# A change to a kernel

A Trainium2 kernel in raw Bass. Each change is traced through the code before it is run; then its result is given, and at the end why.

## The inputs

The reference program's inputs, by name, type and shape:

~~~text
L0_attn_x: float32 [4, 1024, 256]
L0_attn_Wc_down: float32 [256, 128]
L0_attn_Wq_up: float32 [128, 256]
L0_attn_Wkv_up: float32 [128, 32]
L0_attn_Wc_proj: float32 [256, 256]
L0_ffn_centroids: float32 [8, 256]
L0_ffn_ln_g: float32 [8, 256]
L0_ffn_ln_b: float32 [8, 256]
L0_ffn_W1: float32 [8, 256, 1024]
L0_ffn_b1: float32 [8, 1024]
L0_ffn_W2: float32 [8, 1024, 256]
L0_ffn_b2: float32 [8, 256]
~~~

## The kernel

This version passes the check below. Parts that the changes do not touch are left out, as marked.

~~~python
from contextlib import ExitStack
import concourse.bass as bass
import concourse.mybir as mybir
F32 = mybir.dt.float32
BF16 = mybir.dt.bfloat16
I32 = mybir.dt.int32
U32 = mybir.dt.uint32
ALU = mybir.AluOpType
ACT = mybir.ActivationFunctionType
AX = mybir.AxisListType.X
ds = bass.ds
P = 128
B, T, D = 4, 1024, 256
NTOK = B * T
NT = NTOK // P
TB = T // P
NH, HD = 16, 16
LAT = D // 2
GH = 4
NG = NH // GH
NQ = 512
QC = T // NQ
DC = D // P
EPS = 1e-5
SCALE = 1.0 / HD ** 0.5
LOWEST = -3.0e38
E, F = 8, 1024
FC = F // P
NPAR = 2 * DC + FC
NS = NT + E - 1
QPART = (0, 0, 0, 1, 1, 2)
KPART = (0, 1, 2, 0, 1, 0)
NR = len(QPART) * HD
KR = NR + 3
NB = B * NG
LATE = E - 2
QT = 4
RX = 4
OBT = 8
STEPS = [(c, j, max(0, j - c * (NQ // P)) * P) for c in range(QC) for j in range((c + 1) * (NQ // P))]
DIAG = [s for s, (c, j, off) in enumerate(STEPS) if j >= c * (NQ // P)]
LAST = len(STEPS) - 1
C0 = NQ // P - 1
PER = [max(1, NQ // (NQ - off) // 2 * 2) if NQ - off <= NQ // 2 else 1 for _, _, off in STEPS]
UNITS = [[tuple(range(h, h + per)) for h in range(0, GH, per)] for per in PER]
UNIT_AT = [sum(len(u) for u in UNITS[:s]) for s in range(len(STEPS) + 1)]
NU = UNIT_AT[-1]
RB = 4
RING = 4
STB = 3
SUMS = {0: (10,), 1: (11,), 3: (0,), 4: (1, 2), 5: (3,), 7: (4,), 8: (5,), 9: (6,), 10: (7,), 11: (8, 9)}
def unit_of(bank, s):
    w = NQ - STEPS[s][2]
    return bank[:, 0:PER[s] * w].rearrange("p (h q) -> p h q", h=PER[s])
BW = NQ // P
MS = GH * BW
def max_units(c):
    rows = [(h, i) for h in range(GH) for i in range(c * BW, (c + 1) * BW)]
    whole = [(h, i, k, NQ, (k + 1) * BW == i + 1) for h, i in rows for k in range((i + 1) // BW)]
    rests = [(h, i, (i + 1) // BW, (i + 1) % BW * P, True) for h, i in rows if (i + 1) % BW]
    pairs = []
    while rests:
        one = rests.pop(0)
        mate = next(k for k, two in enumerate(rests) if two[3] == NQ - one[3])
        pairs.append([one, rests.pop(mate)])
    return [[m] for m in whole] + pairs
SETS = [max_units(c) for c in range(QC)]
MAXES = SETS[0] + SETS[1]
NM = len(MAXES)
SET_FIRST = [0, len(SETS[0])]
SET_LAST = [len(SETS[0]) - 1, NM - 1]
M_STEPS = 4
FIRST = ("q00", "k", "q01", "q10", "q11")
FIRST_AT = {2: ("q00",), 3: ("k", "q01"), 4: ("q10", "q11")}
PIECES = {"q00": (0, 2), "q01": (0, 6), "k": (1, 3), "q10": (2, 2), "q11": (2, 6)}
ORDER = list(PIECES)
VALUES_AT = (1, 8)
KEYS_AT = (1, 9)
def piece_no(b, name):
    return (b - 1) * len(ORDER) + ORDER.index(name)
def rows_of(name):
    return 2 * QC * HD if name == "k" else P
LEAD = 38
EARLY = 22
MLAT = 5
def schedule():
    cols = [0.0]
    for n in range(NB):
        for s, (_, _, off) in enumerate(STEPS):
            for heads in UNITS[s]:
                cols.append(cols[-1] + len(heads) * (NQ - off) / NQ)
    c0 = cols[UNIT_AT[C0 + 1]]
    def reached(x):
        return EARLY + x * (c0 + LEAD - EARLY) / c0 if x < c0 else x + LEAD
    marks = []
    for r in range(NB):
        for n in range(NM):
            marks.append((NM * r + n, ("max", r, n)))
        for c in range(QC):
            marks.append((NM * r + SET_LAST[c] + MLAT + 0.5, ("m", r, c)))
    marks.append((SET_LAST[0] + 0.3, ("values", 0, None)))
    for b in range(1, B):
        for name, (g, s) in PIECES.items():
            marks.append((reached(cols[NU * (NG * (b - 1) + g) + UNIT_AT[s]]) + 0.2, ("piece", b, name)))
        g, s = VALUES_AT
        marks.append((reached(cols[NU * (NG * (b - 1) + g) + UNIT_AT[s]]) + 0.2, ("values", b, None)))
    marks.sort(key=lambda m: m[0])
    events = [e for _, e in marks]
    at = [sum(v < reached(x) for v, _ in marks) for x in cols]
    return events, at
EVENTS, EVENT_AT = schedule()
FOLD_AT = 6
DONE = []
for event in range(len(EVENTS)):
    if EVENTS[event][0] != "piece":
        DONE.append(event)
    if event and EVENTS[event - 1][0] == "piece":
        DONE.append(event - 1)
DONE_AT = [DONE.index(event) + 1 for event in range(len(EVENTS))]
def beyond(t, start):
    return not isinstance(t, int) or t > start
def inside(t, end):
    return not isinstance(t, int) or t < end
def past(eng, sem, n):
    if beyond(n, 0):
        eng.wait_ge(sem, n)
def alone(eng, spare):
    eng.sem_inc(spare, 1)
def build(nc, x, Wc_down, Wq_up, Wkv_up, Wc_proj, centroids, ln_g, ln_b, W1, b1, W2, b2, out):
    nc.disable_value_cache = True
    with ExitStack() as ctx:
        sb = lambda name, shape, dt=F32: ctx.enter_context(nc.sbuf_tensor(name, shape, dt))
        sem = lambda name: ctx.enter_context(nc.semaphore(name))
        x1_rows = nc.dram_tensor("x1_rows", (NTOK, D), F32, kind="Internal").ap()
        W1s = sb("W1s", [P, DC, E * F])
        ident = sb("ident", [P, P])
        identb = sb("identb", [P, P], BF16)
        eps = sb("eps", [P, 1])
        IDX = sb("IDX", [P, NS], I32)
        EX = sb("EX", [P, NS], I32)
# ... lines 141 to 145 left out
        Y = sb("Y", [P, NT * D])
        LT = sb("LT", [P, NTOK])
        LX = sb("LX", [P, NT, E])
# ... lines 149 to 152 left out
        PT = sb("PT", [P, NPAR, E])
# ... lines 154 to 156 left out
        G = thirds[0:E, 0:NPAR * P]
# ... lines 158 to 168 left out
def load_w2(sp, W2s, w2_v, w2_in, e):
    sp.dma_start(W2s[:, e, :].rearrange("p (c d) -> p c d", c=FC), w2_v[e]).then_inc(w2_in, 16)
def gather_first(pool, Y, x1_rows, IDX, first_x, t):
    pool.indirect_dma_start(out=Y[:, t * D:(t + 1) * D], out_offset=None, in_=x1_rows[:, :],
                            in_offset=bass.IndirectOffsetOnAxis(ap=IDX[:, t:t + 1], axis=0),
                            bounds_check=NTOK - 1, oob_is_err=False).then_inc(first_x[t], 16)
def rows_in(LT, k):
    return LT[:, k * QT * D:(k + 1) * QT * D].rearrange("p (i d) -> p i d", d=D)
def attention(nc, eps, eps2, spare, xv, Wc_down, Wq_up, Wkv_up, Wc_proj, centroids, ident, identb, Y, W1s, w1_v, w1_in,
# ... lines 178 to 180 left out
    with ExitStack() as ctx:
        sb = lambda name, shape, dt=F32: ctx.enter_context(nc.sbuf_tensor(name, shape, dt))
        sem = lambda name: ctx.enter_context(nc.semaphore(name))
        psum = lambda name, shape, dt=F32: ctx.enter_context(nc.psum_tensor(name, shape, dt))
# ... lines 185 to 187 left out
        Q = W2s[:, 0:4, :].rearrange("p e f -> p (e f)").bitcast(BF16)\
            .rearrange("p (g c h q) -> p g c h q", g=NG, c=QC, h=GH)
        room_kv = sb("room_kv", [P, 4 * NQ])
        K = [room_kv[:, k * T // 2:(k + 1) * T // 2].bitcast(BF16) for k in range(2)]
        V = [room_kv[:, T + k * 2 * TB * HD:T + (k + 1) * 2 * TB * HD].rearrange("p (j d u) -> p j d u", j=TB, u=2)
# ... lines 193 to 197 left out
        MP = [sb(f"MP{k}", [P, QC + 1, MS]) for k in range(2)]
        mx = sb("mx", [P, MS])
        mr = sb("mr", [P, 2, MS])
        NMX = [sb(f"NMX{c}", [P, 3, MS], BF16) for c in range(QC)]
        MT = [sb(f"MT{c}", [3 * MS, P], BF16) for c in range(QC)]
# ... lines 203 to 210 left out
        def parts(name):
            if name == "k":
                return [t[:, :] for t in (K1, K2, K3)]
            c = int(name[-1])
            return [t[:, int(name[1]), c * NQ:(c + 1) * NQ] for t in (T1, T2, T3)]
        def weights(name):
            half = 2 * int(name[1])
            return WqT[:, half:half + 2, :, :].rearrange("p g d h -> p (g d h)")
        def piece(pe, b, name, bank):
            if name == "k":
                for c in range(QC):
                    last = pe.matmul(bank[2 * c * HD:2 * (c + 1) * HD, :], Wkv[:, :],
                                     LT[:, b * T + c * NQ:b * T + (c + 1) * NQ], start=True, stop=True)
                return last
            c = int(name[-1])
            return pe.matmul(bank, weights(name), LT[:, b * T + c * NQ:b * T + (c + 1) * NQ], start=True, stop=True)
        def send_keys(sp, b, part):
            for r in range(len(KPART)):
                for c in range(QC):
                    if KPART[r] == part:
                        sp.dma_start(K[b % 2][r * HD:(r + 1) * HD, c * NQ:(c + 1) * NQ],
                                     (K1, K2, K3)[part][2 * c * HD:(2 * c + 1) * HD, :]).then_inc(k_in, 16)
        def send_queries(sp, g, part):
            half, quarter = divmod(g, 2)
            rows = slice(quarter * GH * HD, (quarter + 1) * GH * HD)
            for r in range(len(QPART)):
                for c in range(QC):
                    if QPART[r] == part:
                        sp.dma_start(Q[r * HD:(r + 1) * HD, g, c, :, :].rearrange("d h q -> d (h q)"),
                                     (T1, T2, T3)[part][rows, half, c * NQ:(c + 1) * NQ]).then_inc(q_in[g], 16)
        bank = psum("bank", [P, 8, NQ])
        W = QT * D
        X = Y
        XN = [W1s[:, 0, (2 + k) * F:(3 + k) * F].rearrange("p (i d) -> p i d", i=QT) for k in range(2)]
        XT = [W1s[:, c, e * F:(e + 1) * F].rearrange("p (c t) -> p c t", c=DC) for c, e in ((1, 2), (1, 3), (0, 5))]
        Wd = W1s[:, 0, 4 * F:4 * F + DC * LAT].rearrange("p (c n) -> p c n", c=DC)
        LC = W1s[:, 0, 4 * F + D:4 * F + D + NQ]
        Cn = W1s[0:E, 0, 4 * F + D + NQ:5 * F]
        SD = sb("SD", [P, NT])
        CT = sb("CT", [P, DC, 2 * HD])
# ... lines 251 to 287 left out
        HT = QT - 1
        def x_of(t, i):
            return X[:, t * W + i * D:t * W + (i + 1) * D]
        def normalise(eng, t, i):
            return eng.tensor_scalar(XN[t % 2][:, i, :], x_of(t, i), mv[t % 3][:, i, 0:1], rs[t % 3][:, i:i + 1],
                                     ALU.subtract, ALU.mult)
        def spot(name):
            i = FIRST.index(name)
            return i, room[i % 2][0:rows_of(name), :], left[i][0:rows_of(name), :]
# ... lines 297 to 305 left out
            def made(name, part):
                sp.wait_ge((first1, first2, first3)[part], FIRST.index(name) + 1)
# ... lines 308 to 329 left out
            def third(name):
                i, _, rest = spot(name)
                pool.wait_ge(first2, i + 1)
                pool.tensor_tensor(parts(name)[2], rest, parts(name)[1], ALU.subtract).then_inc(first3, 1)
# ... lines 334 to 350 left out
        def x_logits(dve, b):
            dve.wait_ge(lx_folded, b + 1)
            tiles = slice(b * TB, (b + 1) * TB)
            dve.tensor_tensor(LX[:, tiles, :].rearrange("p (h i) e -> p h i e", h=2),
                              lxp[b][:, 0:TB * E].rearrange("p (i h e) -> p h i e", i=QT, h=2),
                              SD[:, tiles].rearrange("p (h i) -> p h i", h=2).unsqueeze(3)
                              .broadcast_to([P, 2, QT, E]), ALU.mult).then_inc(lx_done, 1)
# ... lines 358 to 360 left out
            def statistics(t, k):
                dve.wait_ge(x_in[t], 16)
                for i in range(QT):
                    last = dve.bn_stats(st[k][:, i, :], x_of(t, i))
                last.then_inc(stats, 1)
                dve.wait_ge(stats, t + 1)
                past(dve, xn_dve, HT * (t - 2))
                past(dve, xn_pool, (QT - HT) * (t - 2))
                for i in range(QT):
                    last = dve.bn_aggr(mv[k][:, i, :], st[k][:, i, :])
                last.then_inc(aggr, 1)
            def inverse(t, k):
                dve.wait_ge(sd_ready, t + 1)
                past(dve, xn_pool, (QT - HT) * (t - 2))
                dve.reciprocal(rs[k][:, :], SD[:, t * QT:(t + 1) * QT]).then_inc(rstd, 1)
            def centre():
                dve.wait_ge(c_in, 16)
                dve.tensor_reduce(cm[0:E, 0:1], Cn, AX, ALU.add).then_inc(c_step, 1)
                dve.wait_ge(c_step, 1)
                dve.tensor_scalar(cm[0:E, 1:2], cm[0:E, 0:1], -1.0 / D, None, ALU.mult).then_inc(c_step, 1)
                dve.wait_ge(c_step, 2)
                dve.tensor_scalar(Cn, Cn, cm[0:E, 1:2], None, ALU.add).then_inc(c_step, 1)
            def remainder(name):
                i, bank, rest = spot(name)
                dve.wait_ge(first1, i + 1)
                dve.tensor_tensor(rest, bank, parts(name)[0], ALU.subtract).then_inc(first_left, 1)
# ... lines 387 to 405 left out
        def down(pe, t):
            pe.wait_ge(xt_copied, t + 1)
            past(pe, lt_copied, t)
            for c in range(DC):
                mm = pe.matmul(ltp, Wd[:, c, :], XT[t % 3][:, c, :], start=c == 0, stop=c == DC - 1)
            mm.then_inc(lt_ready, 1)
        def x_parts(pe, b):
            pe.wait_ge(c_copied, 1)
            if 0 < b < B - 1:
                pe.wait_ge(lx_done, b)
            for h in range(2):
                for c in range(DC):
                    at = 32 * (2 * h + c)
                    mm = pe.matmul(lxp[b][at:at + 32, :], CT[:, c, :], XT[(2 * b + h) % 3][:, c, :], start=True, stop=True)
            mm.then_inc(lx_ready, 1)
        def x_fold(pe, b):
            pe.wait_ge(folds, 3)
            pe.wait_ge(lx_copied, b + 1)
            for i in range(QT):
                mm = pe.matmul(lxp[b][:, 2 * E * i:2 * E * (i + 1)], LC[:, i * P:(i + 1) * P],
                               fold[:, :, :].rearrange("p h e -> p (h e)"), start=True, stop=True)
            mm.then_inc(lx_folded, 1)
        def norm_tensor(pe):
# ... lines 429 to 432 left out
            for t in range(N1):
# ... lines 434 to 453 left out
                for name in FIRST_AT.get(t, ()):
# ... lines 455 to 458 left out
                    past(pe, first_left, i - 1)
                    piece(pe, 0, name, bank).then_inc(first_ready, 1)
        def norm_scalar(act):
            act.wait_ge(eps_set, 1)
            act.activation(root_eps[:, :], eps[:, :], ACT.Sqrt)
            def root(t, k):
                act.wait_ge(aggr, t + 1)
                act.activation(SD[:, t * QT:(t + 1) * QT], mv[k][:, :, 1], ACT.Sqrt, bias=eps[:, :]).then_inc(sd_ready, 1)
            def x_copy(b):
                act.wait_ge(lx_ready, b + 1)
                act.activation(LC, lxp[b], ACT.Copy).then_inc(lx_copied, 1)
            def latent(t, k):
                act.wait_ge(lt_ready, t + 1)
                act.activation(LT[:, t * (QT * P):(t + 1) * (QT * P)], ltp, ACT.Copy).then_inc(lt_copied, 1)
            def second(name):
                i, _, rest = spot(name)
                act.wait_ge(first_left, i + 1)
                act.activation(parts(name)[1], rest, ACT.Copy).then_inc(first2, 1)
# ... lines 477 to 500 left out
        PR = [W2s[:, 4 + k, :].rearrange("p (h q) -> p h q", h=GH) for k in range(RB - 1)]
        late = [W1s[:, c, LATE * F:E * F].rearrange("p (h q) -> p h q", h=GH) for c in range(DC)]
        PR.append(late[0])
        OS, DEN = [late[1][:, c, :] for c in range(QC)], [late[1][:, QC + c, :] for c in range(QC)]
        RC = [sb(f"RC{c}", [P, 2 * GH * NQ // P]) for c in range(QC)]
        den_rows = nc.dram_tensor("den_rows", (QC, 2 * GH, NQ), F32, kind="Internal").ap()
        YT = Y[:, :].rearrange("p (c t) -> p c t", c=DC)
        ST = [bank[:, k, :] for k in range(STB)]
        OB = bank[:, STB, :]
# ... lines 510 to 532 left out
        NQD = NT // QT
        rows = [rows_in(LT, k) for k in range(RX)]
        YC = Y[:, :].rearrange("p (c t) -> p c t", c=DC)
# ... lines 536 to 548 left out
        ROOT = 5
        SOON = 4
# ... lines 551 to 553 left out
        TE = NT + 1
        used = [0]
        def carve(*shape):
            size = 1
            for k in shape:
                size *= k
            at = used[0]
            used[0] += size
            assert used[0] <= 4 * NQ
            flat = room_kv[:, at:at + size]
            if len(shape) == 2:
                return flat.rearrange("p (a b) -> p a b", a=shape[0])
            return flat
# ... lines 567 to 572 left out
        OH = carve(E * TE // 2).bitcast(BF16).rearrange("p (e t) -> p e t", e=E)
# ... lines 574 to 589 left out
        NQT = NT // OBT
        counts_q = Y[:, 0:OBT * P // 2].bitcast(BF16).rearrange("p (q t) -> p q t", t=OBT)
        counts_a = Y[:, NQ:NQ + OBT * NS // 2].bitcast(BF16).rearrange("p (a t) -> p a t", t=OBT)
        TQ = Y[:, 2 * NQ:2 * NQ + NT * P // 2].bitcast(BF16).rearrange("p (q t) -> p q t", t=NT)
        TA = Y[:, 6 * NQ:6 * NQ + NT * 3 * NS // 2].bitcast(BF16).rearrange("p (k a t) -> p k a t", k=3, t=NT)
# ... lines 595 to 605 left out
        def over(ap, shape, axis):
            return ap.unsqueeze(axis).broadcast_to(shape)
        def half_of(t):
            first = QT if t % 2 == 0 else 0
            return bank[:, first:first + QT, :]
        def pj(n):
            return half_of(n // QT)[:, n % QT, :]
# ... lines 613 to 630 left out
        MADE = 15
        def route_masks(pool):
            pool.memset(below[:, :], 1.0).then_inc(made, 1)
            pool.memset(ones[:, :], 1.0).then_inc(made, 1)
            pool.iota(ints[:, :], pattern=[[1, P]], base=0, channel_multiplier=0).then_inc(made, 1)
            pool.iota(intp[:, :], pattern=[[0, 1]], base=0, channel_multiplier=1).then_inc(made, 1)
            pool.wait_ge(made, 4)
            pool.affine_select(out=below[:, :], in_=below[:, :], compare_op=ALU.is_gt, fill=0.0, base=0,
                               pattern=[[1, P]], channel_multiplier=-1).then_inc(made, 1)
            pool.wait_ge(pj_ready, 2 * QT)
            pool.tensor_copy(counts_q, over(ints[:, :], [P, P, OBT], 2)).then_inc(made, 1)
            pool.memset(keep, 1.0).then_inc(made, 1)
            pool.memset(OH, 0.0).then_inc(made, 1)
            pool.tensor_copy(iota, ints[:, 0:2 * NT]).then_inc(made, 1)
            pool.tensor_scalar(first_slot, ints[:, 0:NT], float(P), None, ALU.mult).then_inc(made, 1)
            pool.tensor_scalar(prio, ints[:, 0:E], -1.0, float(E), ALU.mult, ALU.add).then_inc(made, 1)
            pool.tensor_scalar(part, intp[:, :], -1.0, float(P), ALU.mult, ALU.add).then_inc(made, 1)
            pool.tensor_scalar(backward, ints[:, 0:NT], -1.0, float(NT - 1), ALU.mult, ALU.add).then_inc(made, 1)
            pool.wait_ge(made, 13)
            pool.memset(keep[:, :, 0:1], 0.0).then_inc(made, 1)
            pool.tensor_scalar(counts_a, counts_q[:, 0:NS, :], float(P), None, ALU.mult).then_inc(made, 1)
        def route_tensor(pe):
            pe.wait_ge(wp_step, 6)
            for n in range(NT):
                if n == 0:
                    pe.wait_ge(normed, QC * NG * (B - 1) // 2)
                if n == QT:
                    pe.wait_ge(exp_done, NU * NB)
                if n == QT + 3:
                    pe.wait_ge(o_copied, QC * NB)
# ... lines 661 to 669 left out
        def route_scalar(act):
            for t in range(NQD):
                for n in range(QT * t, QT * (t + 1)):
                    act.wait_ge(pj_ready, n + 1)
                    past(act, squared, n - 1)
                    act.activation(square[n % 2], pj(n)[:, 0:D], ACT.Square,
                                   accum_out=ssq[:, n:n + 1]).then_inc(squared, 1)
                act.wait_ge(squared, QT * (t + 1))
                act.activation(sd2[:, t * QT:(t + 1) * QT], ssq[:, t * QT:(t + 1) * QT], ACT.Sqrt, bias=eps[:, :],
                               scale=1.0 / D).then_inc(sd2_ready, 1)
        def route_vector(dve, begin, end):
            def logits(t):
                cols = slice(t * QT, (t + 1) * QT)
                dve.wait_ge(lg_step, 2 * t + 1)
                dve.tensor_tensor(lg[:, cols, :], tl[t % 2][:, :, :], LX[:, cols, :], ALU.add).then_inc(lg_step, 1)
            for t in range(begin, end):
                cols = slice(t * QT, (t + 1) * QT)
                n = ROOT * t
                dve.wait_ge(sd2_ready, t + 1)
                dve.reciprocal(rs2[:, cols], sd2[:, cols]).then_inc(root, 1)
                dve.wait_ge(root, n + 1)
                dve.scalar_tensor_tensor(out=nt[0][:, cols], in0=ssq[:, cols], scalar=EPS * D, in1=rs2[:, cols],
                                         op0=ALU.add, op1=ALU.mult).then_inc(root, 1)
                dve.wait_ge(root, n + 2)
                dve.tensor_tensor(nt[1][:, cols], nt[0][:, cols], rs2[:, cols], ALU.mult).then_inc(root, 1)
                dve.wait_ge(root, n + 3)
                dve.tensor_scalar(nt[2][:, cols], nt[1][:, cols], -0.5 / D, 1.5, ALU.mult, ALU.add).then_inc(root, 1)
                dve.wait_ge(root, n + 4)
                dve.tensor_tensor(nt[0][:, cols], nt[2][:, cols], rs2[:, cols], ALU.mult).then_inc(root, 1)
                dve.wait_ge(root, n + 5)
                past(dve, lg_step, 2 * (t - 1))
                dve.tensor_tensor(tl[t % 2][:, :, :], half_of(t)[:, :, D:D + E],
                                  nt[0][:, cols].unsqueeze(2).broadcast_to([P, QT, E]), ALU.mult).then_inc(lg_step, 1)
                if t == NQD - 1:
                    logits(t)
                    choose(dve)
                dve.wait_ge(xr_in[t % RX], 16 * (t // RX + 1))
                for i in range(QT):
                    row = rows[t % RX][:, i, :]
                    dve.scalar_tensor_tensor(out=row, in0=pj(t * QT + i)[:, 0:D],
                                             scalar=nt[0][:, t * QT + i:t * QT + i + 1], in1=row,
                                             op0=ALU.mult, op1=ALU.add).then_inc(x1_ready, 1)
                if t < NQD - 1:
                    logits(t)
# ... lines 714 to 729 left out
        def sort_scalar(act):
            act.wait_ge(par_t, 1)
            act.activation(PT[:, :, :].rearrange("p k e -> p (k e)"), ptp, ACT.Copy)
        def choose(dve):
            dve.wait_ge(made, MADE)
            dve.wait_ge(lg_step, 2 * NQD)
            dve.tensor_reduce(best, lg, AX, ALU.max).then_inc(rt, 1)
            dve.wait_ge(rt, 1)
            dve.tensor_tensor(tie, lg, over(best, [P, NT, E], 2), ALU.is_equal).then_inc(rt, 1)
            dve.wait_ge(rt, 2)
            dve.tensor_tensor(tie, tie, over(prio, [P, NT, E], 1), ALU.mult).then_inc(rt, 1)
            dve.wait_ge(rt, 3)
            dve.tensor_reduce(best, tie, AX, ALU.max).then_inc(rt, 1)
            dve.wait_ge(rt, 4)
            dve.tensor_tensor(OH[:, :, 1:TE], tie.rearrange("p t e -> p e t"), over(best, [P, E, NT], 1),
# ... lines 745 to 747 left out
            def then(ins):
                n[0] += 1
                ins.then_inc(rt, 1)
                dve.wait_ge(rt, n[0])
# ... lines 752 to 789 left out
        def parts_sent(eng, b, name):
            if name == "k":
                eng.wait_ge(k_in, 16 * QC * len(QPART) * b)
            else:
                for g in (2 * int(name[1]), 2 * int(name[1]) + 1):
                    eng.wait_ge(q_in[g], 16 * QC * len(QPART) * b)
        @block.tensor
        def _(pe):
            def values(b, bank):
                for j in range(TB):
                    last = pe.matmul(bank[:, j * HD:(j + 1) * HD], LT[:, b * T + j * P:b * T + (j + 1) * P],
                                     Wkv[:, HD:2 * HD], start=True, stop=True)
                return last
            def neg_max(r, c, bank):
                pe.wait_ge(nmx_ready, QC * r + c + 1)
                return pe.transpose(bank[0:3 * MS, 0:P // 2].bitcast(BF16), NMX[c][:, :, :], identb[:, :])
            def maxes(r, n, bank):
                b, g = divmod(r, NG)
                if n == 0:
                    pe.wait_ge(k_in, 16 * QC * len(QPART) * (b + 1))
                    pe.wait_ge(q_in[g], 16 * QC * len(QPART) * (b + 1))
                at = 0
                for h, i, k, w, _ in MAXES[n]:
                    last = pe.matmul(bank[:, at:at + w], Q[0:NR, g, i // BW, h, i % BW * P:(i % BW + 1) * P],
                                     K[b % 2][0:NR, k * NQ:k * NQ + w], start=True, stop=True)
                    at += w
                return last
            def event(k):
                kind, a, b = EVENTS[k]
                if k >= RING:
                    pe.wait_ge(ring_done, DONE_AT[k - RING])
                bank = ring[k % RING]
                if kind == "max":
                    last = maxes(a, b, bank)
                elif kind == "m":
                    last = neg_max(a, b, bank)
                elif kind == "values":
                    last = values(a, bank)
                else:
                    last = piece(pe, a, b, bank[0:rows_of(b), :])
                last.then_inc(ring_ready, 1)
            def scores(n, s, u):
                c, j, off = STEPS[s]
                b, g = divmod(n, NG)
                if u == UNIT_AT[s] and j == 0:
                    pe.wait_ge(m_in[g][c], 16 * (b + 1))
                t = NU * n + u
                if t >= STB:
                    pe.wait_ge(exp_done, t - STB + 1)
# ... lines 839 to 843 left out
            def pv(n, s):
                c, j, off = STEPS[s]
                pe.wait_ge(exp_done, NU * n + UNIT_AT[s + 1])
                if s in DIAG:
                    pe.wait_ge(masked, len(DIAG) * n + DIAG.index(s) + 1)
# ... lines 849 to 852 left out
                if s == 0 and n % NG == 0:
                    pe.wait_ge(ring_done, DONE_AT[EVENTS.index(("values", n // NG, None))])
                for h in range(GH):
                    last = pe.matmul(OB[32 * h:32 * h + 32, off:NQ],
                                     V[n // NG % 2][:, j, :, :].rearrange("p d u -> p (d u)"),
                                     PR[(len(STEPS) * n + s) % RB][:, h, off:NQ], start=j == 0, stop=s in (C0, LAST))
                last.then_inc(pv_done, 1)
            norm_tensor(pe)
# ... lines 861 to 870 left out
            for n in range(NB):
                for s in range(len(STEPS)):
                    for u in range(UNIT_AT[s], UNIT_AT[s + 1]):
                        scores(n, s, u)
                        for k in range(EVENT_AT[NU * n + u], EVENT_AT[NU * n + u + 1]):
                            event(k)
                    for t in SUMS.get(s, ()):
# ... lines 878 to 889 left out
                    if n == NB - 1 and s == 7:
# ... lines 891 to 895 left out
                        last.then_inc(wp_turned, 1)
            for t in (LAST - 1, LAST):
                pv(NB - 1, t)
            route_tensor(pe)
            sort_tensor(pe)
        @block.scalar
        def _(act):
            def second(b, name):
                act.wait_ge(ring_done, DONE_AT[EVENTS.index(("piece", b, name))])
                parts_sent(act, b, name)
                act.activation(parts(name)[1], R1[0:rows_of(name), :], ACT.Copy).then_inc(part2, 1)
            def out_copy(n, c):
                act.wait_ge(pv_done, len(STEPS) * n + (LAST if c else C0) + 1)
                past(act, o_out[c], 32 * n)
                act.activation(OS[c], OB[:, :], ACT.Copy).then_inc(o_copied, 1)
            norm_scalar(act)
            for n in range(NB):
                b, g = divmod(n, NG)
                for s, (c, j, off) in enumerate(STEPS):
# ... lines 915 to 917 left out
                    for u in range(UNIT_AT[s], UNIT_AT[s + 1]):
                        heads = UNITS[s][u - UNIT_AT[s]]
                        act.wait_ge(st_ready, NU * n + u + 1)
                        if u == UNIT_AT[s] and t >= RB:
                            act.wait_ge(pv_done, t - RB + 1)
                        act.activation(PR[t % RB][:, heads[0]:heads[-1] + 1, off:NQ], unit_of(ST[(NU * n + u) % STB], s),
                                       ACT.Exp, scale=SCALE).then_inc(exp_done, 1)
                    if s == C0 + 3:
# ... lines 926 to 933 left out
        def _(dve):
            def first_part(k, b, name):
                parts_sent(dve, b, name)
                dve.tensor_copy(parts(name)[0], ring[k % RING][0:rows_of(name), :]).then_inc(part1, 1)
            def residual(k):
                _, b, name = EVENTS[k]
                dve.wait_ge(part1, piece_no(b, name) + 1)
                dve.wait_ge(part3, piece_no(b, name))
                rows = rows_of(name)
                dve.tensor_tensor(R1[0:rows, :], ring[k % RING][0:rows, :], parts(name)[0], ALU.subtract)\
                   .then_inc(ring_done, 1)
            def values(k, b):
                v = ring[k % RING][:, 0:TB * HD].rearrange("p (j d) -> p j d", j=TB)
                past(dve, pv_done, len(STEPS) * NG * (b - 1))
                dve.tensor_copy(V[b % 2][:, :, :, 0], v).then_inc(ring_done, 1)
            def max_rows(k, r, c):
                b, g = divmod(r, NG)
                if r:
                    dve.wait_ge(m_in[(r - 1) % NG][c], 16 * ((r - 1) // NG + 1))
                dve.tensor_copy(MT[c][:, :], ring[k % RING][0:3 * MS, 0:P // 2].bitcast(BF16)).then_inc(ring_done, 1)
            def take_max(k, r, n):
# ... lines 955 to 958 left out
                if any(chunk[-1] for chunk in chunks):
                    past(dve, ring_done, done - 2)
                at = 0
                for h, i, key, w, diag in chunks:
                    c = i // BW
                    dst = MP[r % 2][:, c + key, h * BW + i % BW:h * BW + i % BW + 1]
                    src = ring[k % RING][:, at:at + w]
                    if diag:
                        op = dve.tensor_tensor_reduce(junk[:, done % 2, at:at + w], src, causal[:, NQ - w:NQ], 1.0, LOWEST,
                                                      ALU.add, ALU.max, dst)
                    else:
                        op = dve.tensor_reduce(dst, src, AX, ALU.max)
                    at += w
                op.then_inc(ring_done, 1)
            def merge(k, r):
                dve.wait_ge(ring_done, DONE_AT[k])
                past(dve, nmx_ready, QC * r)
                dve.tensor_tensor(mx[:, :], MP[r % 2][:, 1, :], MP[r % 2][:, 2, :], ALU.max).then_inc(merged, 1)
            def inverse(n, c):
                dve.wait_ge(o_out[c], 32 * (n + 1))
                dve.reciprocal(RC[c][:, :], RC[c][:, :]).then_inc(inverted, 1)
            def centre_rows():
                dve.wait_ge(wp_in, 16)
                dve.tensor_reduce(cm[:, 0:DC], Wpx[:, :, 0:D], AX, ALU.add).then_inc(wp_step, 1)
                dve.wait_ge(wp_step, 1)
                dve.tensor_scalar(cm[:, DC:2 * DC], cm[:, 0:DC], -1.0 / D, None, ALU.mult).then_inc(wp_step, 1)
                dve.wait_ge(wp_step, 2)
                for c in range(DC):
                    dve.tensor_scalar(Wpx[:, c, 0:D], Wpx[:, c, 0:D], cm[:, DC + c:DC + c + 1], None, ALU.add)\
                       .then_inc(wp_step, 1)
            def events(lo, hi):
                for k in range(lo, hi):
                    kind, a, b = EVENTS[k]
                    dve.wait_ge(ring_ready, k + 1)
                    if kind == "max":
                        take_max(k, a, b)
                    elif kind == "m":
                        max_rows(k, a, b)
                    elif kind == "values":
                        values(k, a)
                    else:
                        first_part(k, a, b)
                    if k and EVENTS[k - 1][0] == "piece":
                        residual(k - 1)
                    if EVENTS[k][0::2] == ("max", SET_LAST[1]) and a == NB - 1:
                        merge(k, a)
                    if k and EVENTS[k - 1][0::2] == ("max", SET_LAST[1]) and EVENTS[k - 1][1] < NB - 1:
                        merge(k - 1, EVENTS[k - 1][1])
            norm_vector(dve)
            dve.wait_ge(masks_made, 6)
            dve.wait_ge(ones_set, 6)
            events(0, FOLD_AT + 2)
            x_logits(dve, B - 1)
            events(FOLD_AT + 2, EVENT_AT[0])
            for n in range(NB):
                for s in range(len(STEPS)):
                    events(EVENT_AT[NU * n + UNIT_AT[s]], EVENT_AT[NU * n + UNIT_AT[s + 1]])
                    if n == NB - 1 and s == 4:
                        centre_rows()
                    if n == NB - 1 and s == 7:
                        dve.wait_ge(wp_turned, 1)
                        dve.tensor_copy(R1[:, :], ring[0]).then_inc(wp_step, 1)
                    if n == NB - 1 and s == 8:
                        dve.wait_ge(wp_turned, 2)
                        dve.tensor_copy(Wpx[:, :, D:D + E], ring[1][:, 0:DC * E].rearrange("p (c e) -> p c e", c=DC))\
                            .then_inc(wp_step, 1)
                    if s == C0 + 6 and n % 2:
                        inverse(n, 0)
                    if s == 7 and n and n % 2 == 0:
                        inverse(n - 1, 1)
            route_vector(dve, 0, 1)
            inverse(NB - 1, 1)
            route_vector(dve, 1, NQD)
            sort_vector(dve)
        @block.gpsimd
        def _(pool):
            def third(b, name, left):
                pool.wait_ge(part2, piece_no(b, name) + 1)
                parts_sent(pool, b, name)
                _, p2, p3 = parts(name)
                pool.tensor_tensor(p3, left, p2, ALU.subtract).then_inc(part3, 1)
            def split_max(r, c):
                k = EVENTS.index(("max", r, SET_LAST[c]))
                pool.wait_ge(ring_done, DONE_AT[k])
                if r:
                    pool.wait_ge(ring_ready, EVENTS.index(("m", r - 1, c)) + 1)
                if c:
                    pool.wait_ge(merged, r + 1)
                alone(pool, spare)
                base = M_STEPS * (QC * r + c)
                step = [0]
                def then(op):
                    step[0] += 1
                    op.then_inc(m_step, 1)
                    pool.wait_ge(m_step, base + step[0])
                n0, n1, n2 = (NMX[c][:, a, :] for a in range(3))
# ... lines 1055 to 1060 left out
            def normalise(n, c):
                b, g = divmod(n, NG)
                pool.wait_ge(den_in[c], 16 * (n // 2 + 1))
                y = YT[:, g // 2, b * T + c * NQ:b * T + (c + 1) * NQ]
                pool.tensor_tensor(y, y, DEN[c], ALU.mult).then_inc(normed, 1)
            def splits(lo, hi):
                for k in range(lo, hi):
                    kind, r, n = EVENTS[k]
                    if kind == "max" and n in SET_LAST:
                        split_max(r, SET_LAST.index(n))
            norm_gpsimd(pool)
            splits(0, EVENT_AT[0])
            for n in range(NB):
                b, g = divmod(n, NG)
                for s in range(len(STEPS)):
                    t = len(STEPS) * n + s
                    if s in DIAG:
                        off = STEPS[s][2]
                        pool.wait_ge(exp_done, NU * n + UNIT_AT[s + 1])
                        alone(pool, spare)
                        p = PR[t % RB][:, :, off:off + P]
                        pool.affine_select(out=p, in_=p, compare_op=ALU.is_ge, fill=0.0, base=0,
                                           pattern=[[0, GH], [1, P]], channel_multiplier=-1).then_inc(masked, 1)
                    splits(EVENT_AT[NU * n + UNIT_AT[s]], EVENT_AT[NU * n + UNIT_AT[s + 1]])
                    for name in PIECES:
                        if (g, s - 2) == PIECES[name] and b < B - 1:
                            third(b + 1, name, R1[0:rows_of(name), :])
                    if s == 1 and n and n % 2 == 0:
                        normalise(n - 1, 0)
                    if s == LAST and n and n % 2 == 0:
                        normalise(n - 1, 1)
            normalise(NB - 1, 0)
            route_masks(pool)
            normalise(NB - 1, 1)
            for k in range(RX):
                pool.wait_ge(x1_out[k], 16 * (NQD // RX))
            pool.wait_ge(idx_ready, 1)
            gather_first(pool, Y, x1_rows, IDX, first_x, 0)
        @block.sync
        def _(sp):
            def keys(b):
                for part, made in enumerate((part1, part2, part3)):
                    sp.wait_ge(made, piece_no(b, "k") + 1)
                    send_keys(sp, b, part)
            def queries(b, g):
                for part, made in enumerate((part1, part2, part3)):
                    if b:
                        sp.wait_ge(made, piece_no(b, f"q{g // 2}1") + 1)
                    send_queries(sp, g, part)
            def send_max(r, c):
                b, g = divmod(r, NG)
                sp.wait_ge(ring_done, DONE_AT[EVENTS.index(("m", r, c))])
                sp.dma_start(Q[NR:NR + 3, g, c, :, :].rearrange("a h q -> a (h q)"), MT[c][:, :]).then_inc(m_in[g][c], 16)
            def send_out(n, c):
                b, g = divmod(n, NG)
                sp.wait_ge(o_copied, QC * n + c + 1)
                rows = slice(g % 2 * GH * HD, (g % 2 + 1) * GH * HD)
                y = YT[rows, g // 2, b * T + c * NQ:b * T + (c + 1) * NQ]
                sp.dma_start(y, OS[c][0:P:2, :]).then_inc(o_out[c], 16)
                past(sp, den_out[c], 16 * (n // 2))
                sp.dma_start(RC[c][rows, :], OS[c][1:P:2 * HD, :]).then_inc(o_out[c], 16)
            def store_den(n, c):
                sp.wait_ge(inverted, n // 2 * QC + c + 1)
                past(sp, den_in[c], 16 * (n // 2))
                sp.dma_start(den_rows[c], RC[c][:, :]).then_inc(den_out[c], 16)
            def spread_den(n, c):
                sp.wait_ge(den_out[c], 16 * (n // 2 + 1))
                past(sp, normed, (n // 2 - 1) * QC + c + 1)
                sp.dma_start(DEN[c], den_rows[c].unsqueeze(1).broadcast_to([2 * GH, HD, NQ])).then_inc(den_in[c], 16)
            def sends(lo, hi):
                for k in range(lo, hi):
                    kind, r, c = EVENTS[k]
                    if kind == "m":
                        send_max(r, c)
            norm_sync(sp)
            queries(0, 1)
            sends(0, EVENT_AT[0])
            for n in range(NB):
                b, g = divmod(n, NG)
                for s in range(len(STEPS)):
# ... lines 1141 to 1146 left out
                    if s == 4 and n == NB - 3:
                        sp.dma_start(Wpx[:, :, 0:D], Wc_proj.rearrange("(c p) n -> p c n", p=P)).then_inc(wp_in, 16)
                        for last in (("piece", B - 1, "q11"), ("values", B - 1, None)):
                            sp.wait_ge(ring_ready, EVENTS.index(last) + 1)
                        for g in range(NG):
                            sp.wait_ge(q_in[g], 16 * QC * len(QPART) * B)
                        load_w2(sp, W2s, w2_v, w2_in, E - 1)
                        for k in range(RX):
                            sp.dma_start(rows_in(LT, k), xv[:, k * QT:(k + 1) * QT, :]).then_inc(xr_in[k], 16)
                    if s == 4 and n >= NB - 2:
                        sp.wait_ge(exp_done, NU * n)
                        for e in ((0, 1), (2,))[n - NB + 2]:
                            load_w2(sp, W2s, w2_v, w2_in, e)
                    if s == 4 and n < LATE:
                        sp.dma_start(W1s[:, :, n * F:(n + 1) * F], w1_v[n]).then_inc(w1_in, 16)
                    if b < B - 1:
                        if s == 1 and g:
                            sp.wait_ge(exp_done, NU * n)
                            queries(b + 1, g - 1)
                        if (g, s) == KEYS_AT:
                            keys(b + 1)
                    if s == 1 and g == 0 and b:
                        sp.wait_ge(exp_done, NU * n)
                        queries(b, NG - 1)
                    sends(EVENT_AT[NU * n + UNIT_AT[s]], EVENT_AT[NU * n + UNIT_AT[s + 1]])
                    if s == 3 and n:
                        send_out(n - 1, 1)
                    if s == C0 + 4:
                        send_out(n, 0)
                    if n % 2 and s == C0 + 7:
                        store_den(n, 0)
                    if n % 2 and s == C0 + 8:
                        spread_den(n, 0)
                    if n and n % 2 == 0 and s == 8:
                        store_den(n - 1, 1)
                    if n and n % 2 == 0 and s == 9:
                        spread_den(n - 1, 1)
            send_out(NB - 1, 1)
            sp.wait_ge(st_ready, NU * NB)
            load_w2(sp, W2s, w2_v, w2_in, NG - 1)
            at = 0
            for part in params:
                sp.dma_start(G[:, at:at + part.shape[1]], part[:, :]).then_inc(par_in, 16)
                at += part.shape[1]
            route_sync(sp, store_den, spread_den)
def experts(nc, spare, b2, ident, eps, eps2, Y, W1s, w1_in, W2s, w2_in, x1_rows, LT, IDX, EX, PT, first_x, out):
    with ExitStack() as ctx:
        sb = lambda name, shape, dt=F32: ctx.enter_context(nc.sbuf_tensor(name, shape, dt))
        sem = lambda name: ctx.enter_context(nc.semaphore(name))
        psum = lambda name, shape, dt=F32: ctx.enter_context(nc.psum_tensor(name, shape, dt))
        RING = 8
        FH = F // NQ
        b2s = sb("b2s", [P, E * D])
        XG = sb("XG", [P, D])
        X1, XF = Y[:, 0:RING * D], Y[:, RING * D:2 * RING * D]
        XN = sb("XNf", [P, D])
        XNT = sb("XNT", [P, DC, P])
        WS = LT[:, 0:DC * F].rearrange("p (c f) -> p c f", c=DC)
        HT = [LT[:, DC * F + k * F:DC * F + (k + 1) * F].rearrange("p (f t) -> p f t", f=FC) for k in range(2)]
        z0 = sb("z0", [P, D])
        z1 = sb("z1", [P, D])
        on = sb("on", [P, D])
        O = sb("O", [P, D])
# ... lines 1210 to 1241 left out
        AHEAD = 3
        block = ctx.enter_context(nc.Block())
        def expert(eng, t):
            return eng.value_load(EX[0:1, ds(t, 1)], min_val=0, max_val=E - 1)
        def norms_of(t):
            have = [k for k, u in enumerate((t - 1, t + AHEAD)) if 0 <= u < NS]
            return have[0], have[-1] + 1
        def steps(eng, step, first, end):
            for t in range(first):
                step(t, t % 2)
            with eng.Fori(0, (end - first) // 2) as t2:
                for i in range(first, first + 2):
                    step(2 * t2 + i, i % 2)
            for t in range(first + (end - first) // 2 * 2, NS):
                step(t, t % 2)
        def ring(buf, t):
            return buf[:, ds((t % RING) * D, D)]
        @block.sync
        def _(sp):
            sp.wait_ge(first_x[1], 16)
            sp.dma_start(b2s[:, :], b2.rearrange("(u e) d -> u (e d)", u=1).broadcast_to([P, E * D])).then_inc(b2_in, 16)
        @block.gpsimd
        def _(pool):
            def gather(t):
                pool.wait_ge(x1_kept, t)
                alone(pool, spare)
                pool.tensor_copy(ig[:, :], IDX[:, ds(t, 1)]).then_inc(ig_set, 1)
                pool.wait_ge(ig_set, t - RING + 1)
                alone(pool, spare)
                pool.indirect_dma_start(out=XG[:, :], out_offset=None, in_=x1_rows[:, :],
                                        in_offset=bass.IndirectOffsetOnAxis(ap=ig[:, :], axis=0),
                                        bounds_check=NTOK - 1, oob_is_err=False).then_inc(gathered, 16)
            def keep(t):
                pool.wait_ge(gathered, 16 * (t - RING + 1))
                alone(pool, spare)
                pool.tensor_copy(ring(X1, t), XG[:, :]).then_inc(x1_kept, 1)
            def scatter(t):
                past(pool, scattered, 16 * t)
                alone(pool, spare)
                pool.tensor_copy(io[:, :], IDX[:, ds(t, 1)]).then_inc(io_set, 1)
                pool.wait_ge(io_set, t + 1)
                pool.wait_ge(o_ready, t + 1)
                alone(pool, spare)
                pool.indirect_dma_start(out=out.rearrange("b t d -> (b t) d"),
                                        out_offset=bass.IndirectOffsetOnAxis(ap=io[:, :], axis=0),
                                        in_=O[:, :], in_offset=None,
                                        bounds_check=NTOK - 1, oob_is_err=False).then_inc(scattered, 16)
# ... lines 1289 to 1306 left out
        def _(pe):
            def turn_x(t):
                pe.wait_ge(xn_ready, t + 1)
                past(pe, xnt_ready, DC * t)
                for c in range(DC):
                    last = pe.transpose(xp[:, c * P:(c + 1) * P], XN[:, c * P:(c + 1) * P], ident[:, :])
                last.then_inc(xt_ready, 1)
            def up(t, k):
                pe.wait_ge(xnt_ready, DC * (t + 1))
                for i in range(FH):
                    pe.wait_ge(ws_ready, FH * t + i + 1)
                    for f in range(FC // FH):
                        at = (i * (FC // FH) + f) * P
                        for c in range(DC):
                            mm = pe.matmul(hp[k][i][:, f, :], WS[:, c, at:at + P], XNT[:, c, :],
                                           start=c == 0, stop=c == DC - 1)
                    mm.then_inc(h_ready, 1)
            def down(t, k, e):
                past(pe, z0_ready, t)
                pe.wait_ge(relued, FC * (t + 1))
                for f in range(FC):
                    mm = pe.matmul(yp[:, :], HT[k][:, f, :], W2s[:, ds(e, 1), f * D:(f + 1) * D],
                                   start=f == 0, stop=f == FC - 1)
                mm.then_inc(y_ready, 1)
            def step(t, k):
                e = expert(pe, t)
                if inside(t + 1, NS):
                    up(t + 1, 1 - k)
                if inside(t + 2, NS):
                    turn_x(t + 2)
                down(t, k, e)
# ... lines 1338 to 1344 left out
            def roots(t, lo, hi):
                act.wait_ge(aggr, t + AHEAD + 1)
                last = act.activation(sd[:, lo:hi], mv[:, lo:hi, 1], ACT.Sqrt, bias=eps[:, :])
                if hi == 2:
                    last = act.activation(sd[:, 2:3], mv[:, 1, 1:2], ACT.Sqrt, bias=eps2[:, :], scale=1.0 + EPS)
                last.then_inc(rooted, 1)
            def copy_w(t):
                e = expert(act, t)
                for i in range(FH):
                    past(act, h_ready, FH * (t - 1) + i + 1 if beyond(t, 0) else 0)
                    act.activation(WS[:, :, i * NQ:(i + 1) * NQ], W1s[:, :, ds(e * F + i * NQ, NQ)], ACT.Copy)\
                       .then_inc(ws_ready, 1)
            def relu(t, k):
                e = expert(act, t)
                past(act, y_ready, t - 1)
                for i in range(FH):
                    act.wait_ge(h_ready, FH * t + i + 1)
                    for f in range(FC // FH):
                        ff = i * (FC // FH) + f
                        act.activation(HT[k][:, ff, :], hp[k][i][:, f, :], ACT.Relu,
                                       bias=PT[:, 2 * DC + ff, ds(e, 1)]).then_inc(relued, 1)
            def step(t, k):
                roots(t, *(norms_of(t) if isinstance(t, int) else (0, 2)))
                if inside(t + 2, NS):
                    copy_w(t + 2)
                if inside(t + 1, NS):
                    relu(t + 1, 1 - k)
# ... lines 1372 to 1381 left out
            def affine(t, e):
                dve.wait_ge(xt_ready, t + 1)
                past(dve, h_ready, FH * t)
                for c in range(DC):
                    dve.tensor_scalar(XNT[:, c, :], xp[:, c * P:(c + 1) * P], PT[:, c, ds(e, 1)],
                                      PT[:, DC + c, ds(e, 1)], ALU.mult, ALU.add).then_inc(xnt_ready, 1)
# ... lines 1388 to 1426 left out
                def apply(slot, root, dst, src):
                    return dve.tensor_scalar(dst, src, mv[:, slot, 0:1], rs[:, root:root + 1], ALU.subtract, ALU.mult)
# ... lines 1429 to 1445 left out
_INS = ['L0_attn_x', 'L0_attn_Wc_down', 'L0_attn_Wq_up', 'L0_attn_Wkv_up', 'L0_attn_Wc_proj', 'L0_ffn_centroids',
        'L0_ffn_ln_g', 'L0_ffn_ln_b', 'L0_ffn_W1', 'L0_ffn_b1', 'L0_ffn_W2', 'L0_ffn_b2']
_OUTS = [((4, 1024, 256), 'float32')]
def kernel(**inputs):
# ... lines 1450 to 1455 left out
    for name in _INS:
        a = _np.ascontiguousarray(inputs[name])
        arrays[f"in_{name}_dram"] = a
        args.append(nc.dram_tensor(f"in_{name}_dram", a.shape, _mybir.dt.from_np(a.dtype), kind="ExternalInput").ap())
    for i, (shape, dtype) in enumerate(_OUTS):
        dt = _mybir.dt.from_np(_np.dtype(dtype))
        args.append(nc.dram_tensor(f"out_{i}_dram", shape, dt, kind="ExternalOutput").ap())
# ... lines 1463 to 1467 left out
~~~

## The check

Each version is built for the chip and then run in the instruction-level simulator with its race detector on. The run must end, and the outputs must be finite and agree with the reference within bounds. A version can fail by a data race, a semaphore race, a deadlock, NaN or inf, wrong values, a read of memory that it has not written, or a refusal by the build. The simulator fills memory that was never written with NaN and refuses most reads of bytes that still belong to an earlier tile.

## Change 1, to the kernel above

~~~diff
--- before.py
+++ after.py
@@ -83,6 +83,7 @@
 LEAD = 38
 EARLY = 22
 MLAT = 5
+WORK = {"max": 1.0, "m": 0.3, "values": 0.5, "piece": 2.2}
 def schedule():
     cols = [0.0]
     for n in range(NB):
@@ -107,6 +108,14 @@
     marks.sort(key=lambda m: m[0])
     events = [e for _, e in marks]
     at = [sum(v < reached(x) for v, _ in marks) for x in cols]
+    for n in range(1, NB):
+        first, end = at[NU * n], at[NU * (n + 1)]
+        load = [0.0]
+        for kind, _, _ in events[first:end]:
+            load.append(load[-1] + WORK[kind])
+        for u in range(NU):
+            share = (cols[NU * n + u] - cols[NU * n]) / (cols[NU * (n + 1)] - cols[NU * n]) * load[-1]
+            at[NU * n + u] = first + sum(k <= share for k in load[1:])
     return events, at
 EVENTS, EVENT_AT = schedule()
 FOLD_AT = 6
~~~

### Trace

1. The diff, hunk by hunk.
- Hunk 1 adds the table `WORK`, read only in `schedule()`.
- Hunk 2 rewrites `at[NU*n + u]` for n = 1..15. `events`, `EVENTS`, `DONE` and `DONE_AT` are untouched. `EVENT_AT` feeds the event loops of PE, DVE (`events`), Pool (`splits`) and SP (`sends`), so `ring`, `ring_ready`, `ring_done`, `m_in`, `k_in`, `q_in`, `part1..3`, `R1`, `V`, `K` are reached at other places.

2. Counts. `PER` is 2 at steps 2, 3, 10, 11 and 1 elsewhere. `UNIT_AT` = 0, 4, 8, 10, 12, 16, 20, 24, 28, 32, 36, 38, 40, so NU = 40. Columns at step starts: 0, 4, 7, 9, 10, 14, 18, 22, 26, 30, 33, 35, 36. `max_units(0)`: 4 whole + 6 pairs = 10; `max_units(1)`: 16 + 4 + 6 = 26. NM = 36, `SET_LAST` = [9, 35], c0 = 10, `reached(x)` = x + 38 beyond 10.

3. Is the new `at` a partition? At u = 0 share is 0 and all of `load[1:]` is positive, so block boundaries stay. Share grows with u and stays below `load[-1]`. Every event is issued once, in order, and block 0 is unchanged.

4. Contents of block n: marks in [36n+38, 36n+74). In order: max(n+1, 2), max 3, m(n,1) at 36n+40.5, max 4..14, m(n+1,0) at +50.5, max 15..35, max(n+2, 0), max(n+2, 1). The piece of step 2 has mark +45.2 (after max 9), the piece of step 6 has +56.2 (after max 20).

5. m(n,1) against `pe.wait_ge(m_in[g][c], 16 * (b + 1))` at step 4. Its cumulative load is 2.3. The share per column is at least 36.6/36, and after unit 2 of step 0 (3 columns) it is above 3. The event stays in step 0 on PE, DVE and SP. m(n+1,0) is needed only in block n+1. Closed.

6. Blocks with g = 0 and b < 3 (n = 4, 8) hold q00 and q01. Load is 36 + 0.6 + 4.4 = 41, or 1.139 per column. Cumulative: max 9 at 8.3, q00 at 10.5, max 10 at 11.5, max 14 at 15.5, m at 15.8, max 20 at 21.8, q01 at 24.0, max 21 at 25.0. Shares at step starts: s2 7.97, s3 10.25, s4 11.39, s5 15.9, s6 20.5, s7 25.06, s8 29.6. So q00 moves from step 2 to step 3, and max 10 falls in step 4. `residual(k - 1)` runs with the event after the piece, so the residual of q00 is now in DVE's step 4, after PE's unit 12.

7. Does ScalarE's `second` block a needed exp? It waits `ring_done >= DONE_AT[piece]`, which the residual raises. The lines that call `second` (915 to 917, 926 to 933) are left out, so its place in ScalarE's stream cannot be read. The printed sibling is Pool's `if (g, s - 2) == PIECES[name]`, which runs at the end of step 4, after `splits`, and waits on `part2`.

8. Can PE reach max 10 whatever ScalarE does in steps 3 and 4? An event with load k is issued after unit u when the share at u+1 reaches k. Share after unit 12 is 11 × 1.139 = 12.5 ≥ 11.5, so max 10 follows `scores` of unit 12. That call waits `exp_done >= t - STB + 1`, meaning units 0..9 (steps 0 to 2). The `SUMS[3] = (0,)` pv before it waits for the exps of step 0. If `second` stands before the exps of step 3 or later, the chain resolves. Only a place before step 2's exps would close a cycle. In the old schedule q00 follows unit 8 and max 10 follows unit 9, which needs units 0..6 only.

9. Other pieces.
- g = 2 has the same loads as g = 0.
- g = 1: k has mark +47.2 (after max 11), values +64.2, load 39.3, or 1.092 per column. k at 12.5 follows unit 13 (12 × 1.092 = 13.1), and max 12 at 13.5 follows unit 14. Formerly k followed unit 10 and max 12 followed unit 11.
- `scores` of unit 14 needs the exps of units 0..11, all of step 3. A `second` for k placed before the exps of step 4 still resolves, and Pool's `third` is at step 5.
- q01's follower max 21 (25.0 ≤ 25.06) stays in step 6.

10. Pool order. `split_max(n+1, 0)` at max 9 (8.3) lies in step 2. It waits on `ring_ready` of the earlier m(n,0). `third` waits on `part2`, and no mask that PE needs before unit 14 stands behind it: masks of steps 0 to 3 come earlier, the next is step 8.

11. Buffer reuse. `residual` waits `part3 >= piece_no`, and the q00 `third` at step 4 precedes q01 in step 6. `first_part` waits in `parts_sent`. `values` waits `past(dve, pv_done, ...)`. PE's `k >= RING` wait guards the ring. max(n+2, 0) may move only within block n, behind its `k_in` and `q_in` waits. `keys` is sent at (1, 9) and first needed at the end of g = 2. In block 15 m(15,1), the sole event, has load 0.3 in total: share stays below it until the end of the block.

12. Step 5 is therefore wrong for the tail. Block 15 holds marks ≥ 578, and the maxes end at 575, so it contains only m(15,1) at 580.5. `load` = [0, 0.3]. For u ≤ 39 share < 0.3, so `at[NU*15 + u] = first`, and the event is issued only after unit 39. But `scores(15, 4, 12)` executes `pe.wait_ge(m_in[3][1], 64)`, and the fourth increment comes from `send_max(15, 1)`, which waits on `ring_done` of that event. `max_rows` raises it only after `ring_ready`, which PE raises later in its own stream. PE waits on itself through DVE and SP.

13. Block 14 holds max(15, 2..35) and both m events, spread as in step 5, so it does not stall. The cycle in block 15 rests on printed lines and holds on every schedule. No earlier race was found, so the forecast is a hang at unit 12 of the last block.

Verdict before the run: it deadlocks (chance of passing: 2 in 100).

### Result

The version deadlocked.

~~~text
DeadlockException: Deadlock detected!
simulate(): machine quiescent with 8 timeline(s) still parked — deadlock:
  Core 0: ACT waits for PE, PE waits for SP, SP waits for ACT.
  The program has branches, so an instruction said to be still to come may never run.
  Core 0: ACT is stuck at I-6047 (EventSemaphore, just before kernel.py:932): st_ready (Sem174) is 581 and must be >= 582. PE I-4193 (Matmult, kernel.py:850) would add 1, but comes 1 instruction after I-4192, where PE is stuck; 26 more instructions would add to it.
  Core 0: PE is stuck at I-4192 (EventSemaphore, just before kernel.py:850): m_in3_1 (Sem170) is 48 and must be >= 64. SP I-10183 (DMACopy, kernel.py:1122) would add 16, but comes 4 instructions after I-10176, where SP is stuck.
  Core 0: SP is stuck at I-10176 (DMACopy, kernel.py:1128): o_copied (Sem178) is 30 and must be >= 31. ACT I-6075 (Activation, kernel.py:919) would add 1, but comes 16 instructions after I-6047, where ACT is stuck; 1 more instruction would add to it.
  Core 0: PL is stuck at I-9532 (EventSemaphore, just before kernel.py:1091): exp_done (Sem175) is 581 and must be >= 601. ACT I-6048 (Activation, kernel.py:932) would add 1, but comes 1 instruction after I-6047, where ACT is stuck; 26 more instructions would add to it.
  Core 0: DVE is stuck at I-8381 (TensorCopy, kernel.py:1029): wp_turned (Sem189) is 0 and must be >= 1. PE I-4231 (Matmult, kernel.py:896) would add 1, but comes 28 instructions after I-4192, where PE is stuck; 1 more instruction would add to
~~~

## Trying a fix

Step 12 found it: `m_in3_1` is 48 and must be >= 64. `PER` is 4 at steps 3 and 11, so NU is 38 and 570 + 11 = 581 puts PE at unit 11. SP stops earlier, at `send_out(15, 0)`, with `o_copied` 30. Block 15 needs its old marks.

~~~diff
--- before.py
+++ after.py
@@ -109,5 +109,5 @@
     events = [e for _, e in marks]
     at = [sum(v < reached(x) for v, _ in marks) for x in cols]
-    for n in range(1, NB):
+    for n in range(1, NB - 1):
         first, end = at[NU * n], at[NU * (n + 1)]
         load = [0.0]
~~~

Blocks 1 to 14 stay spread by load. In block 15 the mark 580.5 lies below 578 + 3, so m(15,1) follows unit 2, before unit 11 waits for it. Its inputs come from max 35 of row 15, now after the last unit of block 14, the same order as in the blocks that already ran. What remains is a fault in the unseen tail or the left-out lines, a small risk, since the tail's own event positions are those of the passing version. Chance of passing: 90 in 100.

The patched version passed the check.

The run confirms that a new end for the loop is enough; the patched version was not run on a chip. The patch cures the fault and gives up the respreading of block 15, which has one event to move. "Block 15 needs its old marks" is inexact: the change never altered the marks, only `at`, and any place before step 4 whose own inputs are ready would do. "The same order" holds for max 35 before m(n,1) only: in blocks 1 to 13 max 35 follows unit 36, not the last unit, unit 37. No other printed place shows the slip.

## Why change 1 failed

The rule comes from the code: `("m", n, 1)` must be issued before step 4 of block n, where `scores` waits for `m_in[g][c]`. A share of the block's load does not guarantee that. It held in blocks 1 to 14 because most of their load comes after the event. In the original, `at` put the event of block 15 after unit 2 (543 + 38 > 580.5).

A chip would hang too: the Trainium skill, "Debugging Trainium Hangs", names unsatisfiable semaphore waits as a cause.

The trace in hindsight. Step 12 decided it; its cycle is real, though the message closes through `send_out` and ACT.
- Step 2: "`PER` is 2 at steps 2, 3, 10, 11", "NU = 40": it is 4 at steps 3 and 11; NU = 38, and step 4 starts at unit 11.
- Steps 4, 5: max 4 (+40) precedes m(n,1); "2.3" is 3.3, still in step 0. Step 5's "at least 36.6/36" fails for block 14 (34.6/36, m(14,1) still in step 0) and for block 15, where "Closed" is false, as step 12 saw.
- Steps 6, 8, 13: "unit 12" is 11, as is the 12 in step 12's `scores(15, 4, 12)`; step 8's "units 0..9" is 0..8.
- Step 9: "unit 13", "unit 14", "units 0..11" are 12, 13, 0..10. Step 10's "unit 14" is 13 too.
- Step 12: "39" is 37.

Steps 7 to 9 rested on the left-out calls of `second`. The first run reached block 15 and the patched version passed, so the moved pieces caused no stall.

To carry over. When a change respreads scheduled events in proportion to a block's load, work the sparse last block by hand: a lone event slides to the block's end. Check each event's new place against the wait that consumes it within the same block.
